# A change to a kernel

A Trainium2 kernel in raw Bass. Each change is traced through the code before it is run; then its result is given, and at the end why.

## The inputs

From the reference program:

~~~python
kernel_name = 'mk_gnn_ffn_d2_gnn_r16_6e0166'
~~~

The reference program's inputs, by name, type and shape:

~~~text
x: float32 [6250, 256]
src: int32 [100000]
dst: int32 [100000]
edge_attr_64: float32 [100000, 64]
edge_weight: float32 [100000]
L0_gnn_w_self: float32 [256, 256]
L0_gnn_w_neigh: float32 [256, 256]
L0_ffn_sW1: float32 [256, 256]
L0_ffn_sb1: float32 [256]
L0_ffn_sW2: float32 [256, 128]
L0_ffn_sb2: float32 [128]
L0_ffn_sW3: float32 [128, 256]
L0_ffn_sb3: float32 [256]
L0_ffn_eW1: float32 [4, 256, 128]
L0_ffn_eb1: float32 [4, 128]
L0_ffn_eW2: float32 [4, 128, 64]
L0_ffn_eb2: float32 [4, 64]
L0_ffn_eW3: float32 [4, 64, 256]
L0_ffn_eb3: float32 [4, 256]
L0_ffn_gW: float32 [256, 4]
L0_ffn_gb: float32 [4]
L1_gnn_u: float32 [64, 128]
L1_gnn_W1: float32 [448, 512]
L1_gnn_b1: float32 [512]
L1_gnn_W2: float32 [512, 256]
L1_gnn_b2: float32 [256]
L1_ffn_Wg: float32 [8, 256]
L1_ffn_bg: float32 [8]
L1_ffn_W1: float32 [8, 1024, 256]
L1_ffn_b1: float32 [8, 1024]
L1_ffn_W2: float32 [8, 256, 1024]
L1_ffn_b2: float32 [8, 256]
~~~

## The kernel

This version passes the check below. Parts that the changes do not touch are left out, as marked.

~~~python
import concourse.bass as bass
from concourse import mybir
from contextlib import ExitStack
import itertools
import math
P = 128
D = 256
N = 6250
NT = -(-N // P)
NP = NT * P
G = 7
NG = NT // G
E = 100000
RUN = 4
NC = -(-E // (P * RUN)) * RUN
EP = NC * P
PAD_KEY = NP
NB = NT + 1
RUNS = NC // RUN
SLOTS = 7
ITS = RUNS // SLOTS
assert ITS * SLOTS == RUNS
QC = 112
QJ = NC // QC
COL_PARTS = ((0, 4), (4, QJ))
IDX_PARTS = (0, 3, SLOTS)
HALF_B = 25
X_PARTS = ((0, 1), (1, 3), (3, NG))
assert QC * QJ == NC
STEP4 = 16
HALF4 = 4
NI4 = -(-(-(-E // (P * RUN)) + NT - 1) // STEP4) * STEP4
IJ = -(-NI4 // P)
AHEAD = 4
COUNT_ITS = 7
FIRST = 96
RANKS = 4
UNTIL = 200
# ... lines 39 to 44 stand in the diff
assert NRANK >= NT + 1
EA = 64
ER = EA + 2
RING = 8
assert NC + P <= 2 * 512
NX = 8
HX = 1024
W = 2 * P
NWIDE = -(-(2 * NP - NX * (W - 1)) // W)
NBLK = (2 * NP - NWIDE * W + NX * (P - 1)) // P
NBLK += NBLK % 2
NTAB = NWIDE + 2 + NBLK + 2
SPARE = NBLK + 2 - (2 * NP - NWIDE * W) // P
assert NWIDE % 2 == 0 and SPARE * P >= 2 * W and W == D
CAP = NP + P
ED = D + 1 + NX
assert NG % 2 == 1
# ... lines 62 to 68 left out
ds = bass.ds
class Chain:
    def __init__(self, engine, sem, base=0):
        self.engine, self.sem, self.base, self.n = engine, sem, base, 0
    def add(self, instruction):
        self.n += 1
        instruction.then_inc(self.sem, 1)
    def sync(self):
        self.engine.wait_ge(self.sem, self.base + self.n)
def wide(v, n):
    return v[:, :].unsqueeze(2).to_broadcast([P, G, n])
# ... lines 80 to 82 left out
assert sum(PAIRS, ()) == sum(FOURS, ()) == tuple(range(G))
XN_PARTS = (range(0, 4), range(4, G))
assert NB % 5 == 0
HALVES = ((0, 4 * P), (4 * P, G * P))
SC = 28
# ... lines 88 to 91 left out
QUARTERS = NC // SC // NG
assert QUARTERS == 4 and QUARTERS * SC * NG == NC and 4 * SC // EACH == 28
assert NC % (2 * SC) == 0 and SC % EACH == 0 and 2 * SC % (TURNS * EACH) == 0
H5_BASE, A5_BASE, T5_BASE = NG * 4, NG * 2, NG * 2
def build(nc, a, out):
    ctx = ExitStack()
    def sb(name, shape, dt=f32, scope=None):
        return (scope or ctx).enter_context(nc.sbuf_tensor(name, shape, dt))
    def sem(name):
        return ctx.enter_context(nc.semaphore(name))
    def dram(name, shape, dt=f32):
        return nc.dram_tensor(name, shape, dt, kind="Internal").ap()
    with ctx:
        xn_d = dram("xn_rows", [NP, D])
# ... lines 106 to 111 stand in the diff
        iota_r = sb("iota_r", [P, P])
        upper = sb("upper", [P, P])
        ones = sb("ones", [P, P])
        xr = sb("xr", [P, NT, D])
        rstd = sb("rstd", [P, NT])
        nmr = sb("nmr", [P, NT])
        sd = sb("sd", [P, G])
        eps = sb("eps", [P, 1])
        early = ctx.enter_context(ExitStack())
        pos_i = sb("pos_i", [P, NC], i32, early)
        acc = sb("acc", [P, NB, D], f32, early)
        s_const = sem("constants")
        s_x = [sem(f"x_loaded{g}") for g in range(len(X_PARTS))]
        s_dst = sem("dst_loaded")
# ... lines 126 to 146 left out
        def alone(engine):
            engine.sem_inc(s_turn, 1)
        def normalise(dve, own, x, g, ln, s_var, s_sd, s_rstd):
            nc.vector.memset(ln["nil"][:, 2:3], 0.0)
            for k in range(G):
                last = nc.vector.bn_stats(ln["stats"][:, k, :], x[:, ds(g * G + k, 1), :].squeeze(1))
# ... lines 153 to 165 left out
        def banks(first, width):
            return psum[:, first:first + -(-width // 512), :].rearrange("p b n -> p (b n)")[:, 0:width]
        def top_two(own, gt, g1, rev, n):
            for v, o, eq, sc, key, src in (("v1", "o1", "eq", "sc", "k1", "g"), ("v2", "o2", "eq2", "sc2", "k2", "g2")):
# ... lines 170 to 176 left out
                own.add(nc.vector.tensor_tensor(gt[sc][:, :, :], gt[eq][:, :, :], rev[:, 0:n].unsqueeze(1).to_broadcast([P, G, n]), ALU.mult))
# ... lines 178 to 189 left out
        with ExitStack() as ph:
            it_src = sb("it_src", [P, NC], i32, ph)
            dst_c = sb("dst_c", [P, NC], f32, ph)
            w_c = sb("w_c", [P, NC], f32, ph)
            rows = sb("rows", [P, SLOTS * RUN, D], f32, ph)
            shared = sb("shared", [P, 5 * QJ * P], f32, ph)
            hot = shared[:, 0:RING * RUN * P].rearrange("p (u c n) -> p u c n", u=RING, c=RUN)
            raw_f = shared[0:QC, 0:3 * QJ * P].rearrange("p (n j e) -> p n j e", n=3, j=QJ)
            raw_i = shared[0:QC, 3 * QJ * P:5 * QJ * P].bitcast(i32).rearrange("p (n j e) -> p n j e", n=2, j=QJ)
            idx = sb("idx", [P, SLOTS * RUN], i32, ph)
            tile_b0 = sb("tile_b0", [P, NI4 + AHEAD], f32, ph)
            row_i = sb("row_i", [1, 4, NI4 + AHEAD], i32, ph)
            row4_i = sb("row4_i", [1, 2, NI4 + P], i32, ph)
            iota_i = sb("iota_i", [P, P], i32, ph)
            dst_i = sb("dst_i", [P, NC], i32, ph)
            src_i = sb("src_i", [P, NC], i32, ph)
            dst_f = sb("dst_f", [P, NC], f32, ph)
            src_f = sb("src_f", [P, NC], f32, ph)
            junk = sb("junk", [P, NC], f32, ph)
            junk2 = sb("junk2", [P, NC], f32, ph)
# ... lines 210 to 225 left out
            ddif = sb("ddif", [P, NT], f32, ph)
            geq = sb("geq", [P, IJ, NT], f32, ph)
            prod = sb("prod", [P, IJ, NT], f32, ph)
# ... lines 229 to 239 left out
            kb = sb("kb", [P, NC], f32, ph)
            halves = [j[:, :].bitcast(bf16).rearrange("p (h c) -> p h c", h=2) for j in (junk, junk2)]
            kept = psum[:, RING - 2:RING, :].rearrange("p b n -> p (b n)")
            mask, iota_p = kept[:, 0:NC], kept[:, NC:NC + P]
            rank, pos = dst_f, sb("pos", [P, NC], f32, ph)
            def bank(u):
                return u if u < RING - 2 else u - AHEAD
            def evicted(u):
                return u + 1 + AHEAD if bank(u) in (RING - 2 - AHEAD, RING - 1 - AHEAD) else u + 1
# ... lines 249 to 257 left out
            with nc.Block() as block:
                @block.sync
                def _(sp):
# ... lines 261 to 268 left out
                    for g in range(NG):
                        for h, tiles in enumerate(XN_PARTS):
                            sp.wait_ge(s_xn, g * G + tiles[-1] + 1)
                            first = (g * G + tiles[0]) * P
                            sp.dma_start(xn_d[first:first + len(tiles) * P, :].rearrange("(t p) d -> p t d", p=P),
                                         xn_st[:, tiles[0]:tiles[-1] + 1, :]).then_inc(s_xst[h], 16)
                    sp.sem_inc(s_free0, SLOTS)
                    sp.wait_ge(s_row, 1)
                    with sp.Fori(0, ITS) as it:
                        for u in range(SLOTS):
                            done = sp.value_load(row_i[0:1, 3, ds(it * SLOTS + u, 1)], min_val=1, max_val=NI4 + RING)
                            sp.wait_ge(s_mm, done)
                            sp.sem_inc(s_free0, 1)
                    sp.wait_ge(s_row, 2)
                    sp.dma_start(item_d.unsqueeze(0), row4_i[:, :, :]).then_inc(s_rst, 16)
                    sp.wait_ge(s_rst, 16)
                @block.gpsimd
                def _(pool):
                    own = Chain(pool, s_const)
                    own.add(pool.memset(ident[:, :], 0.0))
                    own.add(pool.memset(ones[:, :], 1.0))
# ... lines 290 to 296 left out
                    own.add(pool.affine_select(out=ident[:, :], in_=ident[:, :], compare_op=ALU.not_equal,
                                               fill=1.0, base=0, pattern=[[-1, P]], channel_multiplier=1))
                    own.add(pool.affine_select(out=upper[:, :], in_=ones[:, :], compare_op=ALU.is_gt,
# ... lines 300 to 303 left out
                    with pool.Fori(0, ITS) as it:
                        for u in range(SLOTS):
# ... lines 306 to 310 left out
                            for c in range(u * RUN, (u + 1) * RUN):
# ... lines 312 to 315 left out
                def _(act):
                    act.wait_ge(s_own, 2)
                    act.wait_ge(s_const, 7)
                    act.dma_start(xd_d[NX * CAP:NX * CAP + SPARE * P, :].rearrange("(r p) d -> p r d", p=P),
                                  zero[:, :].unsqueeze(1).to_broadcast([P, SPARE, ED])).then_inc(s_xdz, 16)
# ... lines 321 to 324 left out
                    def normalised(g):
                        act.wait_ge(s_ln, g + 1)
                        for h, tiles in enumerate(XN_PARTS):
                            if g > 0:
                                act.wait_ge(s_xst[h], 16 * g)
                            for k in tiles:
# ... lines 331 to 339 left out
                    def indices(part, first):
                        c0, c1 = IDX_PARTS[part] * RUN, IDX_PARTS[part + 1] * RUN
                        nc.scalar.activation(idx[:, c0:c1], it_src[:, ds(first + c0, c1 - c0)], ACT.Copy).then_inc(s_idx, 1)
# ... lines 343 to 357 left out
                    def weigh(it, u):
                        act.wait_ge(s_const, 1)
                        act.wait_ge(s_gat[u], it * (16 * RUN) + 16 * RUN)
                        for c in range(RUN):
                            row = rows[:, u * RUN + c, :]
                            last = nc.scalar.activation(row, row, ACT.Copy, scale=w_c[:, ds((it * SLOTS + u) * RUN + c, 1)])
                        last.then_inc(s_got, 1)
                    with act.Fori(0, COUNT_ITS) as it:
                        for u in range(SLOTS):
                            weigh(it, u)
                            if u + 1 in IDX_PARTS:
                                indices(IDX_PARTS.index(u + 1) - 1, (it + 1) * (SLOTS * RUN))
                            source_count(it * SLOTS + u + 1)
                    with act.Fori(COUNT_ITS, ITS - 1) as it:
                        for u in range(SLOTS):
                            weigh(it, u)
                            if u + 1 in IDX_PARTS:
                                indices(IDX_PARTS.index(u + 1) - 1, (it + 1) * (SLOTS * RUN))
# ... lines 376 to 379 left out
                def _(dve):
                    own = Chain(dve, s_own)
                    dve.sem_inc(s_acc, RING)
# ... lines 383 to 392 left out
                    own.add(nc.vector.memset(row_i[:, :, NI4:NI4 + AHEAD], 1))
                    own.add(nc.vector.memset(row4_i[:, :, NI4:NI4 + P], 0))
                    own.add(nc.vector.memset(tile_b0[:, NI4:NI4 + AHEAD], 0.0))
# ... lines 396 to 401 left out
                    dve.sem_inc(s_sgn, 1)
                    def columns(n, to):
                        for h, (j0, j1) in enumerate(COL_PARTS):
                            dve.wait_ge(s_et, 2 * n + h + 1)
                            here = psum[:, 2 * n + h, 0:(j1 - j0) * QC]
                            if n == 0:
                                last = nc.vector.tensor_scalar(to[:, j0 * QC:j1 * QC], here, float(NP - 1), None, ALU.min)
                            else:
                                last = nc.vector.tensor_copy(to[:, j0 * QC:j1 * QC], here)
                            last.then_inc(s_ec, 1)
                    for g in range(NG):
# ... lines 413 to 422 left out
                        dve.sem_inc(s_var, 1)
# ... lines 424 to 442 left out
                    def item_tables(runs_per_item):
# ... lines 444 to 458 left out
                        own.add(nc.vector.tensor_tensor(geq[:, :, :], iend[:, 0:NT].unsqueeze(1).to_broadcast([P, IJ, NT]),
                                                        item_f[:, :].unsqueeze(2).to_broadcast([P, IJ, NT]), ALU.is_le))
# ... lines 461 to 464 left out
                        own.add(nc.vector.tensor_tensor(ddif[:, :], dif[:, 1:NB], dif[:, 0:NT], ALU.subtract))
                        own.sync()
                        own.add(nc.vector.tensor_tensor(prod[:, :, :], geq[:, :, :],
                                                        ddif[:, :].unsqueeze(1).to_broadcast([P, IJ, NT]), ALU.mult))
# ... lines 469 to 473 left out
                        own.add(nc.vector.tensor_scalar(tab[:, 1, :], tab[:, 1, :], float(RUNS - 1), None, ALU.min))
# ... lines 475 to 477 left out
                    own.add(nc.vector.tensor_scalar(upper_half, upper_half, float(NC), 0.5, ALU.add, ALU.mult))
                    own.sync()
                    dve.sem_inc(s_cum, 1)
# ... lines 481 to 483 left out
                    item_tables(P * RUN)
                    own.add(nc.vector.tensor_scalar(sev_i[:, :], tab[:, 1, :], 9363.0, None, ALU.mult))
                    own.add(nc.vector.tensor_tensor(upto[:, :, :], item_f[:, :].unsqueeze(2).to_broadcast([P, IJ, NB]),
                                                    c0_i[:, 0:NB].unsqueeze(1).to_broadcast([P, IJ, NB]), ALU.subtract))
# ... lines 488 to 492 left out
                    own.add(nc.vector.tensor_tensor(upto[:, :, :], upto[:, :, :], ni[:, :].unsqueeze(1).to_broadcast([P, IJ, NB]), ALU.min))
# ... lines 494 to 500 left out
                    dve.sem_inc(s_tab, 1)
# ... lines 502 to 506 left out
                    dve.sem_inc(s_row, 1)
# ... lines 508 to 512 left out
                    def table(row, at):
                        return nc.values_load_multi_w_load_instructions(
                            row_i[0:1, row, ds(at, AHEAD)], [mybir.EngineType.DVE], min_val=row, max_val=NB - 1 if row == 0 else RUNS,
                            skip_runtime_bounds_check_because="tiles and runs are clamped to the last")[1]
                    def onehots(i, u, run):
                        dve.wait_ge(s_mm, i + 1)
                        nc.vector.scalar_tensor_tensor(
                            hot[:, u, :, :], iota_p.unsqueeze(1).to_broadcast([P, RUN, P]), tile_b0[:, ds(i, 1)],
                            dst_c[:, ds((run - 1) * RUN, RUN)].unsqueeze(2).to_broadcast([P, RUN, P]), ALU.add, ALU.is_equal).then_inc(s_hot, 1)
                    def products(first, half):
                        tiles = table(0, first + half * AHEAD)
                        runs = table(1, first + half * AHEAD + AHEAD)
                        for k in range(AHEAD):
                            u = half * AHEAD + k
                            onehots(first + u + AHEAD, (u + AHEAD) % RING, runs[k])
                            dve.wait_ge(s_mm, first + u + RING + 1)
                            dve.wait_ge(s_acc, first + u + RING)
                            there = acc[:, ds(tiles[k], 1), :].squeeze(1)
                            nc.vector.tensor_tensor(there, there, psum[:, bank(u), 0:D], ALU.add).then_inc(s_acc, 1)
                    runs = table(1, 0)
# ... lines 533 to 537 left out
                    dve.wait_ge(s_acc, RING + FIRST)
# ... lines 539 to 543 left out
                    dve.sem_inc(s_cum, 1)
# ... lines 545 to 551 left out
                    dve.sem_inc(s_tab, 1)
# ... lines 553 to 555 left out
                    dve.sem_inc(s_row, 1)
                    dve.sem_inc(s_rank, 1)
# ... lines 558 to 580 left out
                def _(pe):
                    pe.sem_inc(s_mm, RING)
# ... lines 583 to 595 left out
                    nc.tensor.matmul(psum[:, 6, 0:NB + 1], ones[:, :], cum[:, 0, :], start=True, stop=True).then_inc(s_off, 1)
                    pe.wait_ge(s_ec, 6)
                    def in_rows(bank, kinds):
                        for n, k in enumerate(kinds):
                            for j in range(IJ):
                                at = (n * IJ + j) * P
# ... lines 602 to 609 left out
                    def products(it):
                        for half in range(2):
                            at = it * RING + half * AHEAD
                            slots = nc.values_load_multi_w_load_instructions(
                                row_i[0:1, 2, ds(at, AHEAD)], [mybir.EngineType.PE], min_val=0, max_val=(SLOTS - 1) * RUN,
                                skip_runtime_bounds_check_because="a slot is a run's number modulo SLOTS")[1]
                            for k in range(AHEAD):
                                u = half * AHEAD + k
                                pe.wait_ge(s_hot, it * RING + u + 1)
                                pe.wait_ge(s_acc, it * RING + evicted(u))
                                run = pe.value_load(row_i[0:1, 1, ds(at + k, 1)], min_val=1, max_val=RUNS)
                                pe.wait_ge(s_got, run)
                                for c in range(RUN):
                                    last = nc.tensor.matmul(psum[:, bank(u), 0:D], hot[:, u, c, :], rows[:, ds(slots[k] + c, 1), :].squeeze(1),
                                                            start=c == 0, stop=c == RUN - 1)
                                last.then_inc(s_mm, 1)
# ... lines 626 to 644 left out
        with ExitStack() as ph3:
# ... lines 646 to 710 left out
            with nc.Block() as block:
                @block.sync
                def _(sp):
# ... lines 714 to 716 left out
                    for dst, src in (
# ... lines 718 to 726 left out
                        (b3[4:5, :], a["sb3"].unsqueeze(0)),
                        (gw[:, :, :], a["gW"].rearrange("(c p) n -> p c n", p=P)),
                        (gb[:, :], a["gb"].unsqueeze(0)),
                        (b1[:, 0:2], a["sb1"].rearrange("(m p) -> p m", p=P)),
                        (b1[:, 2:6], a["eb1"].rearrange("e p -> p e")),
                        (b2[:, 0:1], a["sb2"].unsqueeze(1)),
# ... lines 733 to 738 left out
                    with sp.Fori(0, NC // SC // 2 - 1) as it:
# ... lines 740 to 744 left out
                def _(pool):
# ... lines 746 to 756 left out
                    def behind_dense(g, first, k):
                        if k in (0, 2) and not first:
# ... lines 759 to 780 left out
                    def scatter(g, first):
                        for q in range(QUARTERS):
# ... lines 783 to 785 left out
                            at = ds(g * (QUARTERS * SC) + q * SC, SC)
                            pool.tensor_copy(sidx[:, h, :], pos_i[:, at]).then_inc(s_side, 1)
                            pool.wait_ge(s_side, g * QUARTERS + q + 1)
                            alone(pool)
                            for c in range(SC):
                                batch = (q * SC + c) // EACH
                                turn = batch % TURNS
                                if c % EACH == 0:
                                    behind_dense(g, first, batch)
                                    if not (first and batch < TURNS):
                                        pool.wait_ge(s_sca[turn], (g * (QUARTERS // 2 * PER_TURN) + batch // TURNS) * (16 * EACH))
                                        alone(pool)
                                pool.indirect_dma_start(
                                    out=edges_d, out_offset=bass.IndirectOffsetOnAxis(ap=sidx[:, h, c:c + 1], axis=0),
                                    in_=stage[:, h, c, :], in_offset=None).then_inc(s_sca[turn], 16)
                    scatter(0, True)
                    with pool.Fori(1, NG) as g:
                        scatter(g, False)
                    for turn in range(TURNS):
                        pool.wait_ge(s_sca[turn], 16 * EACH * PER_TURN * (NC // SC // 2))
                @block.scalar
                def _(act):
                    act.wait_ge(s_w3, 16 * 18)
                    act.wait_ge(s_c3, 7)
                    act.sem_inc(s_t2, 1)
                    act.sem_inc(s_hx, 1)
                    with act.Fori(0, NG) as g:
                        act.wait_ge(s_const, 1)
                        act.wait_ge(s_t2, g * 2 + 1)
                        for j, ks in enumerate(PAIRS):
                            for k in ks:
                                t = g * G + k
                                nc.scalar.activation(xs[:, k, 0:D], xr[:, ds(t, 1), :].squeeze(1), ACT.Identity,
                                                     bias=nmr[:, ds(t, 1)], scale=rstd[:, ds(t, 1)])
                                last = nc.scalar.activation(xs[:, k, D:2 * D], acc[:, ds(t, 1), :].squeeze(1), ACT.Copy)
# ... lines 821 to 833 left out
                        for ks in FOURS:
                            for k in ks:
                                last = nc.scalar.activation(xs[:, k, 0:D], xr[:, ds(g * G + k, 1), :].squeeze(1), ACT.Identity,
# ... lines 837 to 853 left out
                        for ks in FOURS:
                            for k in ks:
                                last = nc.scalar.activation(xs[:, k, 0:D], xr[:, ds(g * G + k, 1), :].squeeze(1), ACT.Identity,
# ... lines 857 to 865 left out
                def _(pe):
                    pe.wait_ge(s_w3, 16 * 18)
                    pe.wait_ge(s_c3, 7)
                    pe.sem_inc(s_x2, 1)
                    pe.sem_inc(s_hc5, 1)
                    with pe.Fori(0, NG) as g:
                        def transposes(j):
# ... lines 873 to 875 left out
                            for k in PAIRS[j]:
                                for c in range(4):
                                    last = nc.tensor.transpose(psum[:, 4 + k % 4, c * P:(c + 1) * P], xs[:, k, c * P:(c + 1) * P], ident[:, :])
                            last.then_inc(s_t1, 1)
                        def products(j):
                            pe.wait_ge(s_t1c, g * 4 + j + 1)
                            for k in PAIRS[j]:
                                for c in range(4):
                                    w = (w_self if c < 2 else w_neigh)[:, c % 2, :]
                                    last = nc.tensor.matmul(psum[:, k // 2, k % 2 * D:(k % 2 + 1) * D], tT[:, k % 4, c, :], w,
                                                            start=c == 0, stop=c == 3)
                            last.then_inc(s_gnn, 1)
# ... lines 888 to 896 left out
                        products(0)
                        transposes(2)
                        products(1)
                        transposes(3)
                        products(2)
                        products(3)
                        for r, ks in enumerate(FOURS):
                            pe.wait_ge(s_y, g * 2 + r + 1)
                            for k in ks:
                                for c in range(2):
                                    at = k % 2 * D + c * P
                                    last = nc.tensor.transpose(psum[:, 4 + k // 2, at:at + P], xs[:, k, c * P:(c + 1) * P], ident[:, :])
# ... lines 909 to 914 left out
                        def logits(ks):
                            for k in ks:
# ... lines 917 to 919 left out
                                last = nc.tensor.matmul(psum[:, 0, k * 4:k * 4 + 4], ones[0:1, :], gb[:, :], start=False, stop=True)
# ... lines 921 to 940 left out
                        for n, (c0, c1) in enumerate(HALVES):
                            for k in range(c0 // P, c1 // P):
                                last = nc.tensor.transpose(psum[0:5, n, k * P - c0:(k + 1) * P - c0], cf[:, k, :], ident[:, :])
# ... lines 944 to 951 left out
                        for ks in FOURS:
                            for k in ks:
                                there = psum[:, 4 + k // 2, k % 2 * D:(k % 2 + 1) * D]
                                for m in range(3):
                                    nc.tensor.matmul(there, h2[:, m, k * P:(k + 1) * P], w3[:, m, :], start=m == 0, stop=False)
                                last = nc.tensor.matmul(there, cfT[:, k * P:(k + 1) * P], b3[:, :], start=False, stop=True)
                            last.then_inc(s_y3, 1)
                        for r, ks in enumerate(FOURS):
                            pe.wait_ge(s_a5, g * 2 + r + 1)
                            for k in ks:
                                for c in range(2):
                                    at = k % 2 * D + c * P
                                    last = nc.tensor.transpose(psum[:, k // 2, at:at + P], xs[:, k, c * P:(c + 1) * P], ident[:, :])
# ... lines 965 to 971 left out
                def _(dve):
                    dve.wait_ge(s_c3, 7)
                    nc.vector.tensor_copy(rev[:, :], rev_i[:, :]).then_inc(s_own3, 1)
                    with dve.Fori(0, NG) as g:
                        own = Chain(dve, s_own3, 1 + g * DENSE0_OWN)
                        def turned(bank, ks):
                            here = banks(bank + ks[0] // 2, len(ks) * D).rearrange("p (k c n) -> p c k n", c=2, n=P)
                            there = yT[:, :, ks[0] * P:(ks[-1] + 1) * P].rearrange("p c (k n) -> p c k n", n=P)
                            return nc.vector.tensor_copy(there, here)
# ... lines 981 to 992 left out
                        for k in range(G):
                            x = xr[:, ds(g * G + k, 1), :].squeeze(1)
# ... lines 995 to 1037 left out
                        assert own.n == DENSE0_OWN, own.n
# ... lines 1039 to 1048 left out
        s_free = sem("moe_dispatch_done")
        s_pad = sem("moe_filled")
        s_sum = sem("rows_stored_out")
        s_dp = [sem(f"moe_slot_moved{k}") for k in range(G)]
        with ExitStack() as ph4:
            sums = sb("sums", [P, NB, P], f32, ph4)
            aggT = sums[0:EA + 1, :, :]
            rcount = sb("rcount", [P, NB], f32, ph4)
            s_own4 = sem("later_vector_own")
            s_one = sem("l1_onehot_ready")
            s_prd = sem("l1_products")
            s_add = sem("l1_added")
            s_row4 = [sem(f"l1_rows_loaded{u}") for u in range(STEP4)]
            s_deg = sem("l1_degrees_in_psum")
            with ExitStack() as ph5:
                items4 = sb("items4", [2, NI4 + P], i32, ph5)
                tile_bi = sb("tile_bi", [P, NI4 + P], i32, ph5)
# ... lines 1066 to 1078 stand in the diff
                                    skip_runtime_bounds_check_because="a run's number is clamped to the last")[1]
                                for k in range(RING):
                                    u = half * RING + k
# ... lines 1082 to 1105 stand in the diff
                        own = Chain(dve, s_own4)
                        own.add(nc.vector.memset(aggT[:, :, :], 0.0))
                        dve.wait_ge(s_rst, 48)
                        own.add(nc.vector.tensor_scalar(tile_b[:, :], tile_bi[:, :], float(P), None, ALU.mult))
                        own.sync()
                        def onehots(it, u):
                            dve.wait_ge(s_row4[u], it * 16 + 16)
                            dve.wait_ge(s_prd, STEP4 - RING + it * STEP4 + u + 1)
                            nc.vector.scalar_tensor_tensor(
                                hot4[:, u % RING, :, :], iota_r[:, :].unsqueeze(1).to_broadcast([P, RUN, P]), tile_b[:, ds(it * STEP4 + u, 1)],
# ... lines 1116 to 1138 stand in the diff
                gw1e = sb("gw1e", [EA, 4, P], f32, ph6)
                u0 = sb("u0", [P, 1], f32, ph6)
                gb1 = sb("gb1", [P, 4], f32, ph6)
                hbias = sb("hbias", [P, 4], f32, ph6)
                gw2 = sb("gw2", [P, 4, D], f32, ph6)
                gb2 = sb("gb2", [P, D], f32, ph6)
                fg = sb("fg", [P, 2, NX], f32, ph6)
                fbg = sb("fbg", [P, NX], f32, ph6)
                rev5 = sb("rev5", [P, NX], f32, ph6)
                rev5_i = sb("rev5_i", [P, NX], i32, ph6)
                spread = sb("spread", [P, G, P], f32, ph6)
                xs6 = sb("xs6", [P, 3, G, ED], f32, ph6)
                token = sb("token", [P, NT], i32, ph6)
                hx5 = sb("hx5", [P, 4, G * P], f32, ph6)
# ... lines 1153 to 1169 left out
                def part(whole, first, *shape):
                    n = math.prod(shape)
                    names = "abc"[:len(shape)]
                    return whole[:, first:first + n].rearrange(f"p ({' '.join(names)}) -> p {' '.join(names)}",
# ... lines 1174 to 1183 left out
                pad_i, nb_i, nb_s = (part(flat, first, NX).bitcast(i32) for first in itertools.islice(after, 3))
# ... lines 1185 to 1220 left out
                NARROW = NWIDE + 2
                LAST = NX * CAP + (SPARE - 1) * P
# ... lines 1223 to 1238 left out
                with nc.Block() as block:
                    @block.sync
                    def _(sp):
                        with nc.allow_non_contiguous_dma(reason="a few hundred biases"):
                            for dst, src in (
                                (gw1e[:, :, :], a["g_W1"][D:D + EA, :].rearrange("p (m n) -> p m n", n=P)),
                                (gw1u, a["g_W1"][D + EA:D + EA + P, :].rearrange("p (m n) -> p m n", n=P)),
                                (u0[:, :], a["g_u"][0, :].unsqueeze(1)),
# ... lines 1247 to 1256 left out
                        with nc.allow_non_contiguous_dma(reason="the experts' biases by hidden unit"):
# ... lines 1258 to 1263 left out
                        sp.wait_ge(s_x3, NT)
                        sp.dma_start(out["y"][(NT - G) * P:NP, :].rearrange("(t p) d -> p t d", p=P), xr[:, NT - G:NT, :]).then_inc(s_sum, 16)
# ... lines 1266 to 1268 left out
                        sp.wait_ge(s_y6, NT)
                        sp.wait_ge(s_tab, 3)
                        def expert(j):
                            return sp.value_load(etab[0:1, ds(j, 1)], min_val=0, max_val=NX - 1)
                        def weights_of(e, u, signal):
                            sp.dma_start(wide_w[:, u, :, :], a["f_W1"][ds(e, 1), :, :].squeeze(0).rearrange("(c p) n -> p c n", p=P)).then_inc(signal, 16)
                        def load_wide(j, u):
                            first = sp.value_load(rtab[0:1, ds(j, 1)], min_val=0, max_val=LAST - P)
                            sp.dma_start(wide_x[:, u, :, :], xd_d[ds(first, W), :].rearrange("(p h) d -> p h d", h=2)).then_inc(s_in[u], 16)
                        for u in range(2):
                            weights_of(expert(u), u, s_in[u])
                        sp.wait_ge(s_free, NG)
                        for u in range(2):
                            load_wide(u, u)
                        with sp.Fori(0, NWIDE // 2 - 1) as it:
# ... lines 1284 to 1290 left out
                        def load_narrow(j, u):
                            first = sp.value_load(rtab[0:1, ds(j + NARROW, 1)], min_val=0, max_val=LAST)
                            sp.dma_start(xb[:, u, :], xd_d[ds(first, P), :]).then_inc(s_in[u], 16)
                        for u in range(2):
                            sp.wait_ge(s_in[u], 16 * NWIDE)
                            sp.sem_inc(s_in[u], 32)
# ... lines 1297 to 1300 left out
                        with sp.Fori(0, NBLK // 2) as it:
# ... lines 1302 to 1313 left out
                    def _(pool):
                        pool.iota(rev5_i[:, :], pattern=[[-1, NX]], base=NX, channel_multiplier=0).then_inc(s_c5, 1)
                        pool.iota(run_i[:, :], pattern=[[CAP, NX]], base=-1, channel_multiplier=0).then_inc(s_c5, 1)
                        pool.iota(token[:, :], pattern=[[P, NT]], base=0, channel_multiplier=1).then_inc(s_c5, 1)
# ... lines 1318 to 1320 left out
                        def bias(g):
                            x = xr[:, ds(g * G, G), :]
                            pool.tensor_tensor(x, x, gb2[:, :].unsqueeze(1).to_broadcast([P, G, D]), ALU.add).then_inc(s_c5, 1)
                        pool.wait_ge(s_w3, 16 * (18 + 8))
                        for g in range(NG):
                            bias(g)
                        def dispatch(g):
                            pool.wait_ge(s_pl7, g + 1)
                            for k in range(G):
                                for n in range(2):
                                    pool.indirect_dma_start(
                                        out=xd_d, out_offset=bass.IndirectOffsetOnAxis(ap=id6[:, g % 3, n, k:k + 1], axis=0),
                                        in_=xs6[:, g % 3, k, :], in_offset=None).then_inc(s_dp[k], 16)
                        def dispatched(g):
                            for k in range(G):
                                pool.wait_ge(s_dp[k], g * 32 + 32)
# ... lines 1337 to 1343 stand in the diff
                        pool.wait_ge(s_n7, NG + 2)
                        pool.wait_ge(s_pl7, NG + 1)
# ... lines 1346 to 1352 stand in the diff
                            alone(pool)
                            pool.tensor_copy(wide_meta[:, u, :, :], wide_early[:, u, :, :]).then_inc(s_meta, 1)
                        wide_tokens(0, 0)
                        with pool.Fori(0, NWIDE // 2) as it:
                            for u in range(2):
                                j = it * 2 + u
                                wide_tokens(j + 1, 1 - u)
                                for h in range(2):
                                    pool.wait_ge(s_yw, j * 2 + h + 1)
                                    alone(pool)
                                    pool.indirect_dma_start(
                                        out=out["y"], out_offset=bass.IndirectOffsetOnAxis(ap=wide_meta[:, u, h, 0:1].bitcast(i32), axis=0),
                                        in_=wide_y[:, u, h, :], in_offset=None, compute_op=ALU.add).then_inc(s_yo, 16)
                                pool.wait_ge(s_yo, (j + 1) * 32)
# ... lines 1367 to 1372 left out
                        with pool.Fori(0, NBLK // 2) as it:
# ... lines 1374 to 1383 left out
                    def _(act):
# ... lines 1385 to 1388 left out
                        def node_rows(g):
                            for k in range(G):
                                t = g * G + k
                                last = nc.scalar.activation(spread[:, k, :], ident[:, :], ACT.Copy, scale=rcount[:, ds(t, 1)])
# ... lines 1393 to 1399 left out
                        def gate_rows(g):
                            act.wait_ge(s_ln6, g + 1)
                            if g >= 3:
                                act.wait_ge(s_free, g - 2)
                            for k in range(G):
                                nc.scalar.activation(xs6[:, g % 3, k, 0:D], xr[:, ds(g * G + k, 1), :].squeeze(1), ACT.Identity,
# ... lines 1406 to 1438 left out
                        act.sem_inc(s_yb, 1)
                        with act.Fori(0, NWIDE // 2) as it:
                            for u in range(2):
                                j = it * 2 + u
                                e = act.value_load(etab[0:1, ds(j, 1)], min_val=0, max_val=NX - 1)
# ... lines 1444 to 1459 left out
                        with act.Fori(0, NBLK // 2) as it:
                            for u in range(2):
                                j = it * 2 + u
                                e = act.value_load(etab[0:1, ds(j + NARROW, 1)], min_val=0, max_val=NX - 1)
# ... lines 1464 to 1476 left out
                    def _(pe):
# ... lines 1478 to 1481 left out
                        def reciprocals(g):
                            pe.wait_ge(s_a5, A5_BASE + g + 1)
                            for n, (c0, c1) in enumerate(HALVES):
                                nc.tensor.matmul(psum[0:EA, n, 0:c1 - c0], ones[:, 0:EA], spread[:, c0 // P:c1 // P, :].rearrange("p k n -> p (k n)"),
                                                 start=True, stop=True).then_inc(s_t5, 1)
                        def hidden(g):
                            pe.wait_ge(s_tc5, T5_BASE + g * 2 + 2)
                            pe.wait_ge(s_x3, g * G)
                            for q in range(8):
# ... lines 1491 to 1493 left out
                                mean = aggT[0:EA, ds(g * G + c0 // P, (c1 - c0) // P), :].rearrange("p k n -> p (k n)")
                                nc.tensor.matmul(psum[:, 4 + q % 4, 0:c1 - c0], gw1e[:, m, :], mean, start=True, stop=True).then_inc(s_h5, 1)
                        def counts(g):
                            pe.wait_ge(s_n7, g + 1)
                            nc.tensor.matmul(psum[:, 3, 0:NX], ones[:, :], cnt6[:, :], start=True, stop=True)
# ... lines 1499 to 1509 left out
                        def turn(g, k):
# ... lines 1511 to 1513 left out
                            for c in range(2):
                                last = nc.tensor.transpose(psum[:, k % 2, c * P:(c + 1) * P], xs6[:, g % 3, k, c * P:(c + 1) * P], ident[:, :])
# ... lines 1516 to 1555 left out
                        def expert(j):
                            return pe.value_load(etab[0:1, ds(j, 1)], min_val=0, max_val=NX - 1)
                        def wide_transpose(j, u, n):
# ... lines 1559 to 1561 left out
                            for c in range(2):
                                for h in range(2):
                                    last = nc.tensor.transpose(psum[:, 0, c * W + h * P:c * W + (h + 1) * P],
                                                               wide_x[:, u, h, c * P:(c + 1) * P], ident[:, :])
# ... lines 1566 to 1568 left out
                        with pe.Fori(0, NWIDE // 2) as it:
                            for u in range(2):
# ... lines 1571 to 1580 left out
                                for h in range(2):
                                    for m in range(M):
# ... lines 1583 to 1586 left out
                                        last = nc.tensor.matmul(psum[:, 5 + h, 0:D], wide_hT[:, m, h * P:(h + 1) * P],
                                                                fw2[:, ds(e, 1), m, :].squeeze(1), start=m == 0, stop=m == M - 1)
                                    last.then_inc(s_m2, 1)
                        def transpose_x(j, u, n):
                            pe.wait_ge(s_in[u], n + LOADED)
                            pe.wait_ge(s_xc, j + TURNED)
                            for c in range(2):
                                last = nc.tensor.transpose(psum[:, 0, c * P:(c + 1) * P], xb[:, u, c * P:(c + 1) * P], ident[:, :])
# ... lines 1595 to 1606 left out
                        with pe.Fori(0, NBLK // 2) as it:
                            for u in range(2):
# ... lines 1609 to 1611 left out
                                for m in range(M):
                                    last = nc.tensor.transpose(psum[:, 3 + m // 4, m % 4 * P:(m % 4 + 1) * P], hs[:, m * P:(m + 1) * P], ident[:, :])
# ... lines 1614 to 1621 left out
                                for m in range(M):
                                    last = nc.tensor.matmul(psum[:, 5, 0:D], hT[:, m, :], fw2[:, ds(now, 1), m, :].squeeze(1), start=m == 0, stop=m == M - 1)
                                last.then_inc(s_m2, 1)
                    @block.vector
                    def _(dve):
# ... lines 1627 to 1633 left out
                        def node_columns(g):
                            for n, (c0, c1) in enumerate(HALVES):
                                dve.wait_ge(s_t5, T5_BASE + g * 2 + n + 1)
                                mean = aggT[0:EA, ds(g * G + c0 // P, (c1 - c0) // P), :]
                                nc.vector.tensor_tensor(mean, mean, psum[0:EA, n, 0:c1 - c0].rearrange("p (k n) -> p k n", n=P), ALU.mult).then_inc(s_tc5, 1)
# ... lines 1639 to 1644 left out
                        def statistics(g, k):
                            dve.wait_ge(s_x3, g * G + k + 1)
                            last = nc.vector.bn_stats(ln6["stats"][:, k, :], xr[:, ds(g * G + k, 1), :].squeeze(1))
                            if k == G - 1:
                                own.add(last)
                        def node_sums(g, ks):
                            dve.wait_ge(s_c5, g + 7)
                            for k in ks:
                                dve.wait_ge(s_o5, g * G + k + 1)
                                x = xr[:, ds(g * G + k, 1), :].squeeze(1)
# ... lines 1655 to 1669 left out
                        def gates(g):
                            dve.wait_ge(s_lg6, g + 1)
                            nc.vector.tensor_tensor(gt5["g"][:, :, :], psum[:, 2, 0:NX * G].rearrange("p (k e) -> p k e", e=NX),
                                                    fbg[:, :].unsqueeze(1).to_broadcast([P, G, NX]), ALU.add).then_inc(s_gl6, 1)
# ... lines 1674 to 1685 left out
                        def places(g):
# ... lines 1687 to 1693 left out
                            for n, of in enumerate(("o1", "o2")):
                                own.add(nc.vector.tensor_tensor(sel6[:, n, :, :], gt5[of][:, :, :], pos6[:, :, :], ALU.mult))
# ... lines 1696 to 1722 left out
                        own = Chain(dve, s_own4, 4)
# ... lines 1724 to 1778 left out
                        dve.sem_inc(s_tab, 1)
# ... lines 1780 to 1815 left out
                        with dve.Fori(0, NBLK // 2) as it:
                            for u in range(2):
# ... lines 1818 to 1828 left out
                                nc.vector.tensor_tensor(yb[:, u, :], psum[:, 5, 0:D], fb2[:, ds(e, 1), :].squeeze(1), ALU.add).then_inc(s_yb, 1)
# ... lines 1830 to 1864 left out
~~~

## The check

Each version is built for the chip and then run in the instruction-level simulator with its race detector on. The run must end, and the outputs must be finite and agree with the reference within bounds. A version can fail by a data race, a semaphore race, a deadlock, NaN or inf, wrong values, a read of memory that it has not written, or a refusal by the build. The simulator fills memory that was never written with NaN and refuses most reads of bytes that still belong to an earlier tile. The race detector takes semaphore waits and drains, with what follows from them, as order. Queue order serves between TensorE's matmuls and transposes, except in the row-tile case below; on another engine it does not order a compute instruction's write after an earlier compute instruction's read, whatever the distance. It also counts as data races, when nothing orders them, two engines on one PSUM bank and 32-partition quadrant, reads included; two matmuls from different row tiles of one tiling mode into one bank and quadrant; and two Pool instructions in which different Q7 cores both read or both write the same 16 partitions, the cores being counted from each operand's start partition. A wait on an engine's compute instruction covers its earlier compute instructions. Most reads of SBUF or PSUM bytes last written under another tensor's name are refused, padding included.

## Change 1, to the kernel above

~~~diff
--- before.py
+++ after.py
@@ -39,6 +39,8 @@
 NI_A = 248
 assert NI_A % 8 == 0 and FIRST % 8 == 0 and UNTIL % 8 == 0
 assert RUNS + NT - 1 <= NI_A <= NI4
+ITS4 = (RUNS + NT - 1) // STEP4
+assert ITS4 * STEP4 + HALF4 == RUNS + NT - 1
 assert COUNT_ITS * SLOTS + 1 == NT + 1
 assert COUNT_ITS * SLOTS + NT + 1 - SLOTS <= FIRST
 NRANK = RANKS * (UNTIL - FIRST) // 8
@@ -106,6 +108,7 @@
         edges_d = dram("sorted_edges", [EP, ER])
         item_d = dram("item_rows", [2, NI4 + P], i32)
         xd_d = dram("dispatched", [NX * CAP + SPARE * P, ED])
+        degrees_d = dram("degrees_moved", [NB, P])
         hx_d = dram("hidden_parts", [NG * P, 4 * G * P])
         psum = ctx.enter_context(nc.psum_tensor("psum", [P, 8, 512], f32))
         ident = sb("ident", [P, P])
@@ -1066,13 +1069,15 @@
                 tile_b = sb("tile_b", [P, NI4 + P], f32, ph5)
                 rows4 = sb("rows4", [P, STEP4, RUN, ER], f32, ph5)
                 hot4 = sb("hot4", [P, RING, RUN, P], f32, ph5)
+                degrees = sb("degrees", [NB, P], f32, ph5)
+                s_deg_in = sem("l1_degrees_moved")
                 with nc.Block() as block:
                     @block.sync
                     def _(sp):
                         sp.dma_start(tile_bi[:, :], item_d[0:1, :].partition_broadcast(P).squeeze(1)).then_inc(s_rst, 16)
                         sp.dma_start(items4[:, :], item_d).then_inc(s_rst, 16)
                         sp.wait_ge(s_rst, 48)
-                        with sp.Fori(0, NI4 // STEP4) as it:
+                        with sp.Fori(0, ITS4) as it:
                             for half in range(2):
                                 runs = nc.values_load_multi_w_load_instructions(
                                     items4[1:2, ds(it * STEP4 + half * RING, RING)], [mybir.EngineType.SP], min_val=0, max_val=NC // RUN - 1,
@@ -1082,24 +1087,35 @@
                                     sp.wait_ge(s_prd, it * STEP4 + u + 1)
                                     sp.dma_start(rows4[:, u, :, :], edges_d[ds(runs[k] * (P * RUN), P * RUN), :].rearrange(
                                         "(p c) f -> p c f", c=RUN)).then_inc(s_row4[u], 16)
+                        runs = nc.values_load_multi_w_load_instructions(
+                            items4[1:2, ITS4 * STEP4:ITS4 * STEP4 + HALF4], [mybir.EngineType.SP], min_val=0, max_val=NC // RUN - 1,
+                            skip_runtime_bounds_check_because="a run's number is clamped to the last")[1]
                         for u in range(HALF4):
-                            sp.wait_ge(s_prd, NI4 + u + 1)
-                            sp.dma_start(rows4[:, u, :, :], edges_d[EP - P * RUN:EP, :].rearrange("(p c) f -> p c f", c=RUN)).then_inc(s_row4[u], 16)
+                            sp.wait_ge(s_prd, ITS4 * STEP4 + u + 1)
+                            sp.dma_start(rows4[:, u, :, :], edges_d[ds(runs[u] * (P * RUN), P * RUN), :].rearrange(
+                                "(p c) f -> p c f", c=RUN)).then_inc(s_row4[u], 16)
+                        sp.wait_ge(s_add, RING + ITS4 * STEP4 + HALF4)
+                        sp.dma_start(degrees_d.unsqueeze(0), aggT[EA:EA + 1, :, :]).then_inc(s_deg_in, 16)
+                        sp.wait_ge(s_deg_in, 16)
+                        sp.dma_start(degrees[:, :], degrees_d).then_inc(s_deg_in, 16)
+                        sp.wait_ge(s_deg_in, 32)
                     @block.tensor
                     def _(pe):
                         pe.sem_inc(s_prd, STEP4)
-                        with pe.Fori(0, NI4 // STEP4) as it:
+                        def products(it, u):
+                            pe.wait_ge(s_one, it * STEP4 + u + 1)
+                            pe.wait_ge(s_add, it * STEP4 + u + 1)
+                            for c in range(RUN):
+                                last = nc.tensor.matmul(psum[0:EA + 1, u % RING, 0:P], rows4[:, u, c, 0:EA + 1], hot4[:, u % RING, c, :],
+                                                        start=c == 0, stop=c == RUN - 1)
+                            last.then_inc(s_prd, 1)
+                        with pe.Fori(0, ITS4) as it:
                             for u in range(STEP4):
-                                pe.wait_ge(s_one, it * STEP4 + u + 1)
-                                pe.wait_ge(s_add, it * STEP4 + u + 1)
-                                for c in range(RUN):
-                                    last = nc.tensor.matmul(psum[0:EA + 1, u % RING, 0:P], rows4[:, u, c, 0:EA + 1], hot4[:, u % RING, c, :],
-                                                            start=c == 0, stop=c == RUN - 1)
-                                last.then_inc(s_prd, 1)
-                        pe.wait_ge(s_add, RING + NI4)
-                        for b in range(NB):
-                            last = nc.tensor.matmul(psum[:, 0, b:b + 1], aggT[EA:EA + 1, b, :], ones[EA:EA + 1, 0:1], start=True, stop=True)
-                        last.then_inc(s_deg, 1)
+                                products(it, u)
+                        for u in range(HALF4):
+                            products(ITS4, u)
+                        pe.wait_ge(s_deg_in, 32)
+                        nc.tensor.transpose(psum[:, HALF4, 0:NB], degrees[:, :], ident[0:NB, 0:NB]).then_inc(s_deg, 1)
                     @block.vector
                     def _(dve):
                         dve.sem_inc(s_add, RING)
@@ -1116,23 +1132,30 @@
                                 rows4[:, u, :, EA + 1:EA + 2].bitcast(i32).to_broadcast([P, RUN, P]), ALU.add, ALU.is_equal).then_inc(s_one, 1)
                         for u in range(HALF4):
                             onehots(0, u)
-                        with dve.Fori(0, NI4 // STEP4) as it:
+                        def add(it, u, tile):
+                            dve.wait_ge(s_prd, STEP4 + it * STEP4 + u + 1)
+                            dve.wait_ge(s_add, RING + it * STEP4 + u)
+                            there = aggT[:, ds(tile, 1), :].squeeze(1)
+                            nc.vector.tensor_tensor(there, there, psum[0:EA + 1, u % RING, 0:P], ALU.add).then_inc(s_add, 1)
+                        def tiles_of(first):
+                            return nc.values_load_multi_w_load_instructions(
+                                items4[0:1, ds(first, HALF4)], [mybir.EngineType.DVE], min_val=0, max_val=NB - 1,
+                                skip_runtime_bounds_check_because="a tile's number is a count of at most NB - 1 buckets")[1]
+                        with dve.Fori(0, ITS4) as it:
                             for quarter in range(4):
-                                tiles = nc.values_load_multi_w_load_instructions(
-                                    items4[0:1, ds(it * STEP4 + quarter * HALF4, HALF4)], [mybir.EngineType.DVE], min_val=0, max_val=NB - 1,
-                                    skip_runtime_bounds_check_because="a tile's number is a count of at most NB - 1 buckets")[1]
+                                tiles = tiles_of(it * STEP4 + quarter * HALF4)
                                 for k in range(HALF4):
                                     u = quarter * HALF4 + k
                                     if quarter < 3:
                                         onehots(it, u + HALF4)
                                     else:
                                         onehots(it + 1, k)
-                                    dve.wait_ge(s_prd, STEP4 + it * STEP4 + u + 1)
-                                    dve.wait_ge(s_add, RING + it * STEP4 + u)
-                                    there = aggT[:, ds(tiles[k], 1), :].squeeze(1)
-                                    nc.vector.tensor_tensor(there, there, psum[0:EA + 1, u % RING, 0:P], ALU.add).then_inc(s_add, 1)
+                                    add(it, u, tiles[k])
+                        tiles = tiles_of(ITS4 * STEP4)
+                        for u in range(HALF4):
+                            add(ITS4, u, tiles[u])
                         dve.wait_ge(s_deg, 1)
-                        nc.vector.tensor_scalar(rcount[:, :], psum[:, 0, 0:NB], 1.0, None, ALU.max).then_inc(s_own4, 1)
+                        nc.vector.tensor_scalar(rcount[:, :], psum[:, HALF4, 0:NB], 1.0, None, ALU.max).then_inc(s_own4, 1)
                         dve.wait_ge(s_own4, own.n + 1)
                         nc.vector.reciprocal(rcount[:, :], rcount[:, :]).then_inc(s_own4, 1)
             with ExitStack() as ph6:
@@ -1337,7 +1360,8 @@
                             pool.sem_inc(s_free, 1)
                         for g in range(NG - 1):
                             dispatch(g)
-                            dispatched(g)
+                            if g < NG - 3:
+                                dispatched(g)
                         dispatch(NG - 1)
                         pool.iota(zero8[:, D:D + 1].bitcast(i32), pattern=[[0, 1]], base=NP, channel_multiplier=1).then_inc(s_c5, 1)
                         pool.wait_ge(s_c5, NG + 7)
@@ -1346,7 +1370,8 @@
                         for e in range(NX):
                             pool.indirect_dma_start(out=xd_d, out_offset=bass.IndirectOffsetOnAxis(ap=pad_i[:, e:e + 1], axis=0),
                                                     in_=zero8, in_offset=None).then_inc(s_pad, 16)
-                        dispatched(NG - 1)
+                        for g in range(NG - 3, NG):
+                            dispatched(g)
                         pool.wait_ge(s_sum, 16 * NG)
                         def wide_tokens(j, u):
                             pool.wait_ge(s_xc, j + 1)
~~~

### Trace

1. Hunks in order.
 - Constants: `ITS4` and its assert.
 - New DRAM tensor `degrees_d` [NB, P].
 - ph5: new SBUF `degrees` [NB, P] and semaphore `s_deg_in`. The SP loop shrinks to `ITS4` trips with a tail of `HALF4` table-driven loads, then aggT row 64 goes to DRAM and back.
 - PE: `products` helper, `ITS4` trips plus tail, and one transpose into PSUM bank `HALF4` in place of NB matmuls into bank 0.
 - DVE: `add` and `tiles_of` helpers, a tail, and `rcount` read from bank `HALF4`.
 - Pool: `dispatched(g)` is skipped for g = 4, 5 in the loop and made for 4, 5, 6 after the pad scatters. This touches `s_dp[k]`, `s_free`, `xs6`, `id6`.

2. Constants. NT = 49, RUNS = 196, NC = 784, NB = 50, NI4 = 256. RUNS + NT - 1 = 244, ITS4 = 15, and 15*16 + 4 = 244, so the assert holds. Are 244 items enough? Tiles 0 to 48 each touch ceil(end/512) - floor(start/512) runs, which sum to at most 196 + 48 = 244. Items past that belong to the pad tile 49, which no node uses. The dropped trips carried nothing needed.

3. SP loads. Item i waits `s_prd >= i + 1`. PE seeds 16, so this means product i-16 is done. Item 0 passes at once, item 16 needs 17, and tail item 240 needs 241, which is product 224. The DVE read of `rows4` in onehots(i-16) precedes product i-16 through `s_one`. Slots 0 to 3 receive 15 loads in the loop and one in the tail. The largest run, 195, ends at 195*512 + 512 = 100352 = EP, in bounds. `items4` columns 240 to 243 are inside NI4 + P.

4. DVE onehots. Four go before the loop, and 15 trips of 16 follow, 244 in all. The last call is onehots(15, 3), where `s_row4[3] >= 15*16+16` = 256 is exactly its sixteenth load. Its `s_prd` wait is 8 + 243 + 1 = 252, product 235, which frees the same `hot4` slot. PE issues product 235 inside the loop, so no cycle appears.

5. Products and adds. Product i waits `s_one >= i+1` and `s_add >= i+1`. The latter is add i-8 with the seed of 8, so the bank is evacuated. For i = 243 both ask 244. Add i waits `s_prd >= 17 + i`, at most 260, and PE's total is 16 + 244 = 260. It also waits `s_add >= 8 + i`, which orders the read-modify-write of `aggT`. The last add brings `s_add` to 252, and SP waits `RING + ITS4*STEP4 + HALF4` = 252. The counts agree.

6. Could the degrees round trip race? SP stores `aggT[EA:EA+1]`, shape [1, 50, 128], into `degrees_d.unsqueeze(0)` of the same shape, after all adds. It waits 16, loads `degrees`, and waits 32. Only one DMA is in flight per threshold, so each wait has one possible cause. The Trainium skill (DMA: Bandwidth & Descriptors) asks for the completion semaphore between a DMA and one that reads its result, and `sp.wait_ge(s_deg_in, 16)` supplies it.

7. Transpose: `degrees` [50, 128] with `ident[0:50, 0:50]` gives [128, 50] fp32 in bank 4, from SBUF to PSUM, legal for TensorE. out[p, b] = aggT[64, b, p], the value the old matmuls formed. Bank 4 was last written by product 236 and read by add 236. PE's wait on `s_deg_in >= 32` follows the last add, so neither a bank conflict nor an unordered row tile remains. DVE reads the bank after `s_deg`. `own.n` is still 2, so `s_own4` ends at 4, matching `Chain(dve, s_own4, 4)`. `degrees` adds 512 bytes per partition, which is small.

8. Pool buffers. Does skipping `dispatched` free a ring slot too early or starve someone? `gate_rows(g)` waits `s_free >= g - 2`. For g = 6 that is 4, given by dispatched(0) to (3), which remain in the loop. Slot 6 % 3 = 0 was last read by dispatch 3, which is waited. SP's `s_free >= NG` comes after all seven. The definitions of `zero8` and `flat`, and whether a DVE wait between wants `s_free` 5 or 6, are in left-out lines.

9. Pool semaphore. `dispatch(g)` issues two indirect DMAs per k with `.then_inc(s_dp[k], 16)`, and `dispatched(g)` waits `s_dp[k] >= g*32 + 32`.
 - Before: at every wait, all issued increments on `s_dp[k]` were covered by the threshold. After dispatch(6), the total was 224 and the wait was 224.
 - Now: dispatched(3) waits 128 with 128 issued, clean. Then dispatch(4), dispatch(5) and dispatch(6) are issued with no `s_dp` wait between them, so 224 is in flight. dispatched(4) then waits 160.

10. Can something hold dispatch(5) behind dispatch(4)'s completion? Its only printed wait is `pool.wait_ge(s_pl7, g + 1)`, which comes from computed places and not from DMA completion. `s_n7`, `s_pl7` and `s_c5` before the pads do not cover `s_dp` in the printed lines either. The Trainium skill (DMA: Bandwidth & Descriptors) says that nothing orders DMAs across the 16 engines, and that when two DMAs in flight share a semaphore, a later one's engine completions can fill an earlier one's count. So `s_dp[k] >= 160` can be met by increments of dispatch(5) or (6) instead of dispatch(4). The same holds for 192.

11. Is it harmless in data? The final wait of 224 covers everything, and printed users of `s_free` ask at most 4 or exactly 7, so values would come out right. The check nevertheless fails a wait that different increments can meet, and the intermediate waits at 160 and 192 are of that kind.

12. Weighing. The rewritten ph5 loop and transpose close on their counts. The standing fault is the shared `s_dp[k]` across three unfinished dispatches, followed by partial thresholds. It does not depend on schedule or data. A secondary risk, an alias of `zero8` or `flat` with `xs6`, lies in unseen lines. The forecast is a semaphore race at dispatched(4).

Verdict before the run: it fails with a semaphore race (chance of passing: 23 in 100).

### Result

The version failed with a semaphore race.

~~~text
SemaphoreRace: Pool (I-7061) waits for semaphore $194 moe_slot_moved0 >= 160, which can be met by Pool (I-6903) (incremented it to 144), Pool (I-6906) (incremented it to 160) and also by Pool (I-6989) (incremented it to 208), Pool (I-6992) (incremented it to 224): on hardware the wait may pass after either.
~~~

## Trying a fix

Steps 9 and 10 found this fault: `moe_slot_moved0` is `s_dp[0]`, its threshold 160 is `dispatched(4)`, and increments to 208 and 224 belong to `dispatch(6)`. One repair is to wait only for the total, 224, behind the pad scatters and still raise `s_free` to `NG`; this keeps the deferred waits.

~~~diff
--- before.py
+++ after.py
@@ -1371,6 +1371,6 @@
                             pool.indirect_dma_start(out=xd_d, out_offset=bass.IndirectOffsetOnAxis(ap=pad_i[:, e:e + 1], axis=0),
                                                     in_=zero8, in_offset=None).then_inc(s_pad, 16)
-                        for g in range(NG - 3, NG):
-                            dispatched(g)
+                        dispatched(NG - 1)
+                        pool.sem_inc(s_free, 2)
                         pool.wait_ge(s_sum, 16 * NG)
                         def wide_tokens(j, u):
~~~

`dispatched(NG - 1)` waits for 224 on each `s_dp[k]`, which needs all 14 increments of 16, so no other set can meet it. `s_free` gets 4 in the loop, 1 here and 2 more, hence 7 as SP asks. The waits at 160 and 192 are gone. A reader of `xs6` or `zero8` bytes, or a wait for 5 or 6, in left-out lines could still surface, but the run had already passed the pad scatters. Chance of passing: 86 in 100.

The patched version passed the check.

The run confirms that the wait for 224 on each `s_dp[k]` passes the check, though not on a chip, where the patched version was not run. The patch cures the fault and keeps the deferral. It gives up `s_free` reaching 5 and 6 before all seven dispatches have landed. The forecast's remark on `xs6`, `zero8` and waits for 5 or 6 was a guess at left-out lines. The printed lines show no second place to mend.

## Why change 1 failed

For a wait for at least a count, an increment that it did not count is safe when ordered after the wait or after the increments that it counted. At the wait for 160, the increments of dispatches 5 and 6 were neither in the printed lines; the message names only those of dispatch 6. The Trainium skill's DMA page gives the mechanism: a later DMA's engine completions can fill the count of an earlier one on the same semaphore. Before the change, the `dispatched(g)` after each `dispatch(g)` kept a single dispatch in flight per threshold.

A chip would probably compute correctly (not run). The early pass is real, but it only raises `s_free` to 5 or 6, while the printed waits ask at most 4 (`g - 2`) or `NG`, and the 224 waits precede the seventh unit. Waits on `s_free` in left-out lines are not visible.

The trace in hindsight. Steps 9 and 10 decided it, and their finding holds. One phrase of step 9 does not: 224 is the total issued on each `s_dp[k]`, not the amount in flight. `dispatched(3)` had already waited for 128 of it, so at most 96 could be outstanding. The counts recounted for the ph5 part hold too: 244 items, `s_prd` up to 260, `s_add` at 252, `s_row4[3]` at 256, the `hot4` slot freed by product 235.

Step 2 leans on left-out item-table lines, and step 8 on unseen `s_free` waits and the definition of `zero8`. The patched version keeps the ph5 rewrite and the move of the waits behind the pad scatters, so the check accepts both together. The doubt in step 12 about an alias with `xs6` brought no failure there. The wait at 192, which step 10 also blamed, has the same ambiguity but is not named in the message; the patch removes it too.

To carry over. When a change defers completion waits so that several DMAs on one semaphore are in flight, recount each threshold against every increment that can arrive before its wait passes. With nothing else ordering those DMAs, of the waits on that semaphore only one for the full issued total identifies which of them have landed.
